# Moving the visits at which batch pairs join the expert loop, with the item tables for the first pairs (JOIN and EARLY)

A Trainium2 kernel in raw Bass, reviewed for correctness before it was run.

## The reference

~~~python
import numpy as np
import jax
import jax.numpy as jnp
def _softmax(x, axis=-1):
    return jax.nn.softmax(x, axis=axis)
def _gelu(x):
    return jax.nn.gelu(x, approximate=True)
def _silu(x):
    return jax.nn.silu(x)
def _sigmoid(x):
    return jax.nn.sigmoid(x)
def _layernorm(x, axis=-1, eps=1e-05):
    m = jnp.mean(x, axis=axis, keepdims=True)
    v = jnp.var(x, axis=axis, keepdims=True)
    return (x - m) / jnp.sqrt(v + eps)
def _scatter_add(tgt, idx, src, axis=0):
    return tgt.at[idx].add(src)
def _segment_sum(src, seg, n):
    return jax.ops.segment_sum(src, seg, n)
kernel_name = 'mk_decoder_postln_d1_seqx_r4_3c8a14'
def setup_inputs(seed: int=0):
    np.random.seed(seed)
    _w = jnp.asarray
    def _rec_inputs():
        import jax
        import jax.numpy as jnp
        _rk = jax.random.key(seed)
        x = -0.0003929 + 0.9999 * jax.random.normal(jax.random.fold_in(_rk, 1), (16, 128, 256), jnp.float32)
        _lenS = 128 - jax.random.randint(jax.random.fold_in(_rk, 7), (16,), 0, max(1, 128 // 4) + 1, jnp.int32)
        _lenS2 = 128 - jax.random.randint(jax.random.fold_in(_rk, 8), (16,), 0, max(1, 128 // 4) + 1, jnp.int32)
        _ctx_1024P = jax.random.normal(jax.random.fold_in(_rk, 11), (16, 16, 256), jnp.float32)
        _ctx_1024c = jax.random.dirichlet(jax.random.fold_in(_rk, 511), 0.3 * jnp.ones((16,), jnp.float32), (16, 128))
        _ctx_1024t = jnp.einsum('bsk,bkd->bsd', _ctx_1024c, _ctx_1024P)
        _ctx_1024t = _ctx_1024t * jax.lax.rsqrt(jnp.mean(jnp.square(_ctx_1024t)) + 1e-12) * 0.953939
        ctx_1024 = 2.81802e-05 + 1.00001 * (_ctx_1024t + 0.3 * jax.random.normal(jax.random.fold_in(_rk, 611), (16, 128, 256), jnp.float32))
        return (x, ctx_1024)
    x, ctx_1024 = _rec_inputs()
    def _L0_attn_setup():
        import jax, jax.numpy as jnp
        import numpy as np
        EMBED = 256
        N_HEAD = 16
        HEAD_DIM = EMBED // N_HEAD
        key = jax.random.key(seed)
        ks = jax.random.split(key, 9)
        def xavier(k, shape, fan_in, fan_out):
            bound = float(np.sqrt(6.0 / (fan_in + fan_out)))
            return jax.random.uniform(k, shape, jnp.float32, -bound, bound)
        x = jax.random.normal(ks[0], (4, 512, EMBED), jnp.float32)
        wq = xavier(ks[1], (N_HEAD, EMBED, HEAD_DIM), EMBED, HEAD_DIM)
        wk = xavier(ks[2], (N_HEAD, EMBED, HEAD_DIM), EMBED, HEAD_DIM)
        wv = xavier(ks[3], (N_HEAD, EMBED, HEAD_DIM), EMBED, HEAD_DIM)
        bq = jnp.zeros((N_HEAD, 1, HEAD_DIM), jnp.float32)
        bk = jnp.zeros((N_HEAD, 1, HEAD_DIM), jnp.float32)
        bv = jnp.zeros((N_HEAD, 1, HEAD_DIM), jnp.float32)
        bnd = 1.0 / float(np.sqrt(EMBED))
        wo = jax.random.uniform(ks[4], (EMBED, EMBED), jnp.float32, -bnd, bnd)
        bo = jax.random.uniform(ks[5], (EMBED,), jnp.float32, -bnd, bnd)
        return {'x': x, 'wq': wq, 'bq': bq, 'wk': wk, 'bk': bk, 'wv': wv, 'bv': bv, 'wo': wo, 'bo': bo}
    _L0_attn_all = _L0_attn_setup()
    _L0_attn_in = {k: v for k, v in _L0_attn_all.items() if k in ('wq', 'bq', 'wk', 'bk', 'wv', 'bv', 'wo', 'bo')}
    del _L0_attn_all
    def _L0_xattn_setup():
        import jax, jax.numpy as jnp
        import numpy as np
        B, T, D = (8, 512, 256)
        key = jax.random.key(seed)
        k1, k2, k3, k4 = jax.random.split(key, 4)
        k = jax.random.normal(k1, (B, T, D), dtype=jnp.float32)
        v = jax.random.normal(k2, (B, T, D), dtype=jnp.float32)
        w = jax.random.uniform(k3, (D,), dtype=jnp.float32, minval=0.0005, maxval=0.008)
        u = 0.1 * jax.random.normal(k4, (D,), dtype=jnp.float32)
        return {'k': k, 'v': v, 'w': w, 'u': u}
    _L0_xattn_all = _L0_xattn_setup()
    _L0_xattn_in = {k: v for k, v in _L0_xattn_all.items() if k in ('w', 'u')}
    del _L0_xattn_all
    def _L0_ffn_setup():
        import jax, jax.numpy as jnp
        import numpy as np
        B, S, H, E, K, F = (4, 512, 256, 8, 128, 1024)
        key = jax.random.key(seed)
        k0, k1, k2, k3 = jax.random.split(key, 4)
        sc = lambda d: 1.0 / np.sqrt(d).astype(np.float32)
        return {'x': jax.random.normal(k0, (B, S, H), jnp.float32), 'Wg': jax.random.normal(k1, (E, H), jnp.float32) * sc(H), 'W1': jax.random.normal(k2, (E, H, F), jnp.float32) * sc(H), 'b1': jnp.zeros((E, F), jnp.float32), 'W2': jax.random.normal(k3, (E, F, H), jnp.float32) * sc(F), 'b2': jnp.zeros((E, H), jnp.float32)}
    _L0_ffn_all = _L0_ffn_setup()
    _L0_ffn_in = {k: v for k, v in _L0_ffn_all.items() if k in ('Wg', 'W1', 'b1', 'W2', 'b2')}
    del _L0_ffn_all
    return {'x': x, 'ctx_1024': ctx_1024, 'L0_attn_wq': _L0_attn_in['wq'], 'L0_attn_bq': _L0_attn_in['bq'], 'L0_attn_wk': _L0_attn_in['wk'], 'L0_attn_bk': _L0_attn_in['bk'], 'L0_attn_wv': _L0_attn_in['wv'], 'L0_attn_bv': _L0_attn_in['bv'], 'L0_attn_wo': _L0_attn_in['wo'], 'L0_attn_bo': _L0_attn_in['bo'], 'L0_xattn_w': _L0_xattn_in['w'], 'L0_xattn_u': _L0_xattn_in['u'], 'L0_ffn_Wg': _L0_ffn_in['Wg'], 'L0_ffn_W1': _L0_ffn_in['W1'], 'L0_ffn_b1': _L0_ffn_in['b1'], 'L0_ffn_W2': _L0_ffn_in['W2'], 'L0_ffn_b2': _L0_ffn_in['b2']}
def reference(x, ctx_1024, L0_attn_wq, L0_attn_bq, L0_attn_wk, L0_attn_bk, L0_attn_wv, L0_attn_bv, L0_attn_wo, L0_attn_bo, L0_xattn_w, L0_xattn_u, L0_ffn_Wg, L0_ffn_W1, L0_ffn_b1, L0_ffn_W2, L0_ffn_b2):
    import jax
    import jax.numpy as jnp
    def _L0_attn_ref(x, wq, bq, wk, bk, wv, bv, wo, bo):
        import jax, jax.numpy as jnp
        import numpy as np
        EMBED = 256
        N_HEAD = 16
        HEAD_DIM = EMBED // N_HEAD
        q = jnp.einsum('bsd,hde->bhse', x, wq) + bq
        k = jnp.einsum('bsd,hde->bhse', x, wk) + bk
        v = jnp.einsum('bsd,hde->bhse', x, wv) + bv
        scale = 1.0 / jnp.sqrt(jnp.asarray(q.shape[-1], q.dtype))
        scores = jax.nn.softmax(jnp.einsum('bhse,bhte->bhst', q, k) * scale, axis=-1)
        att = jnp.einsum('bhst,bhte->bhse', scores, v)
        b, h, s, e = att.shape
        att = att.transpose(0, 2, 1, 3).reshape(b, s, h * e)
        return att @ wo.T + bo
    def _L0_xattn_ref(k, v, w, u):
        import jax, jax.numpy as jnp
        import numpy as np
        B, T, D = (8, 512, 256)
        Tn = k.shape[-2]
        kt = jnp.moveaxis(k, -2, 0)
        vt = jnp.moveaxis(v, -2, 0)
        ed = jnp.exp(-w)
        eg = jnp.exp(w)
        def step(carry, xs):
            A, Bm = carry
            kk, vv, t = xs
            out = A + jnp.exp(u + kk) * (vv * Bm + jnp.maximum(t - 1.0, 0.0))
            inc = jnp.where(t == 0.0, 0.0, 1.0)
            A = ed * A + inc * jnp.exp(kk) * vv
            Bm = eg * Bm + inc * jnp.exp(-kk)
            return ((A, Bm), out)
        A0 = jnp.zeros_like(kt[0])
        B0 = jnp.zeros_like(kt[0])
        ts = jnp.arange(Tn, dtype=k.dtype)
        (_, _), out = jax.lax.scan(step, (A0, B0), (kt, vt, ts))
        return jnp.moveaxis(out, 0, -2)
    def _L0_ffn_ref(x, Wg, W1, b1, W2, b2):
        import jax, jax.numpy as jnp
        import numpy as np
        B, S, H, E, K, F = (4, 512, 256, 8, 128, 1024)
        b, s, h = x.shape
        logits = jnp.einsum('bsh,eh->bse', x, Wg)
        Sm = jnp.swapaxes(jax.nn.softmax(logits, axis=-1), 1, 2)
        G, I = jax.lax.top_k(Sm, K)
        ex = jnp.take_along_axis(x[:, None, :, :], I[..., None], axis=2)
        h1 = jax.nn.gelu(jnp.einsum('bekh,ehf->bekf', ex, W1) + b1[None, :, None, :])
        out = jnp.einsum('bekf,efh->bekh', h1, W2) + b2[None, :, None, :]
        out = G[..., None] * out
        new_x = jnp.zeros_like(x).at[jnp.arange(b)[:, None, None], I].add(out)
        return new_x
    x = _layernorm(x + _L0_attn_ref(x, L0_attn_wq, L0_attn_bq, L0_attn_wk, L0_attn_bk, L0_attn_wv, L0_attn_bv, L0_attn_wo, L0_attn_bo), axis=-1)
    x = _layernorm(x + _L0_xattn_ref(x, ctx_1024, L0_xattn_w, L0_xattn_u), axis=-1)
    x = _layernorm(x + _L0_ffn_ref(x, L0_ffn_Wg, L0_ffn_W1, L0_ffn_b1, L0_ffn_W2, L0_ffn_b2), axis=-1)
    return x
_drawn_inputs = setup_inputs
def setup_inputs(seed=0):
    import zlib
    import numpy as np
    out = dict(_drawn_inputs(seed))
    spreads = {'L0_attn_bq': (0.0, 0.368),
     'L0_attn_bk': (0.0, 0.8),
     'L0_attn_bv': (0.0, 0.276),
     'L0_ffn_b1': (0.0, 0.1),
     'L0_ffn_b2': (0.0, 0.1)}
    factors = {'L0_attn_bo': 2.894}
    for name, (base, spread) in spreads.items():
        noise = np.random.default_rng([zlib.crc32(name.encode()), seed]).standard_normal(out[name].shape)
        drawn = base * np.exp(spread * noise) if base else spread * noise
        out[name] = jnp.asarray(drawn.astype(out[name].dtype))
    for name, factor in factors.items():
        out[name] = (out[name] * factor).astype(out[name].dtype)
    return out
~~~

## The kernel before

This version passed the check below.

Parts that the change does not touch are left out, as marked.

~~~python
import itertools
from contextlib import ExitStack
import concourse.bass as bass
from concourse import mybir
F32 = mybir.dt.float32
F32R = mybir.dt.float32r
F16 = mybir.dt.float16
BF16 = mybir.dt.bfloat16
ALU = mybir.AluOpType
ACT = mybir.ActivationFunctionType
AX_X = mybir.AxisListType.X
P = 128
EPS = 1e-5
def decoder_layer(nc, x, ctx_in, wq, wk, wv, wo, cols, bv, bo, wg, w1, b1, w2, b2, out):
    B, S, D = x.shape
    E, _, F = w1.shape
    H = 16
    DH = D // H
    C = D // P
    HC = H // C
    HQ = HC // 2
    FC = F // P
    G = FC // 2
    PAIR = 2
    NPAIR = B // PAIR
    TOK = PAIR * S
    BOTH = 2 * TOK
    VW = DH + 1
    TWO = 2 * DH
    QUADS = PAIR * C * 2
    UNITS = PAIR * C
    PW = C * F // G
    assert S == P and C == 2 and DH == 16 and BOTH == 512 and NPAIR * PAIR == B
    assert len(JOIN) == NPAIR
    VISITS = JOIN[-1] + E
    KEPT = range(E, JOIN[-2] + E)
    def active(n):
        return [p for p in range(NPAIR) if JOIN[p] <= n < JOIN[p] + E]
    def ring(n):
        return sorted(active(n), key=lambda p: p % 3)
# ... lines 41 to 51 left out
    ITEMS = plan()
    LINE = [item for line in ITEMS for item in line]
    LAST_DOWN = [max(i for i, (kind, m, _) in enumerate(LINE) if kind == "D" and m == n) for n in range(VISITS)]
# ... lines 55 to 64 left out
    def ended(i):
        return [(n, [p for p in range(NPAIR) if n == JOIN[p] + E - 1]) for n in range(VISITS - 1) if LAST_DOWN[n] == i]
    FIRST_UNIT = list(itertools.accumulate((units(n) for n in range(VISITS)), initial=0))
    FIRST_ITEM = list(itertools.accumulate((len(line) for line in ITEMS), initial=0))
    PIECES = FIRST_PIECES + [piece for n in range(VISITS) for k in range(len(ITEMS[n])) for piece in splits(n, k)]
    EVACUATED = list(itertools.accumulate((PAIR * len(active(n)) for n in range(VISITS)), initial=0))
# ... lines 71 to 77 left out
    def places(p):
        if p == 0:
            return {}
        if p <= len(EARLY):
            return EARLY[p - 1]
        return {s: FIRST_ITEM[JOIN[p]] + at for s, at in STEADY.items()}
    AT = [places(p) for p in range(NPAIR)]
    def steps(item):
        return [(p, s) for p in range(NPAIR) for s, at in AT[p].items() if at == item]
    with ExitStack() as ctx:
        def sb(name, shape, dt=F32):
            return ctx.enter_context(nc.sbuf_tensor(name, shape, dt))
        def sem(name):
            return ctx.enter_context(nc.semaphore(name))
# ... lines 92 to 176 left out
        up_two = ctx.enter_context(nc.psum_tensor("up_ps", [P, 2, BOTH], F32))
        down_two = ctx.enter_context(nc.psum_tensor("down_ps", [P, 2, 512], F32))
        bank_two = [ctx.enter_context(nc.psum_tensor(f"bank{i}", [P, 2, 512], F32)) for i in range(2)]
# ... lines 180 to 186 left out
        w_parts = nc.dram_tensor("w_parts", [E, 2, 2, G, P, PW], F32, kind="Internal").ap()
# ... lines 188 to 297 left out
        CONSTS = 7
# ... lines 299 to 344 left out
        def _(sp):
# ... lines 346 to 411 left out
            for n in range(VISITS):
                for k in range(len(ITEMS[n])):
# ... lines 414 to 423 left out
                    for p, s in steps(FIRST_ITEM[n] + k):
                        if s == X_BIAS and second(p):
                            load_x(p + 1)
                        if s == QK and p > 1 and p + 1 < NPAIR:
                            load_x(p + 1)
                        if s == WO and p + 1 < NPAIR:
                            load_ctx(p + 1)
                    for _, left in ended(FIRST_ITEM[n] + k - STORE_AFTER):
# ... lines 432 to 436 left out
        def _(pe):
# ... lines 438 to 528 left out
            def attend(p, s):
                x_ps, k_bank, q_bank, v_bank = head_banks(p)
                if s == X:
# ... lines 532 to 536 left out
                    turn(by_chunk(x_ps), x_in).then_inc(xt_ps, 1)
                if s == QK:
                    if p > 1:
                        pe.wait_ge(ctx_t_ready, p)
# ... lines 541 to 560 left out
                for u in range(UNITS):
# ... lines 562 to 565 left out
                    if s == VALUES[u]:
                        weigh_values(p, u)
                if s == ATT:
                    pe.wait_ge(att_ready, UNITS * (p + 1))
                    turn(by_chunk(bank[2]), att).then_inc(att_t_ps, 1)
                if s == WO:
                    if first(p):
                        pe.wait_ge(proj_ready, 4)
                    pe.wait_ge(att_t_ready, p + 1)
                    project_rows(by_tile(bank[3])[:, 0, :], 3, 0, att_hi, att_lo)
                    project_rows(by_tile(bank[3])[:, 1, :], 3, 1, att_hi, att_lo).then_inc(wo_ps, 1)
                if s == CTX:
                    pe.wait_ge(ctx_loaded, 16 * (p + 1))
                    turn(by_chunk(bank[1]), ctx_sb).then_inc(ctx_t_ps, 1)
                if s == Y1:
                    pe.wait_ge(y1_ready, p + 1)
                    turn(by_chunk(bank[0]), y1).then_inc(y1t_ps, 1)
                if s == BACK:
                    pe.wait_ge(mix_ready, p + 1)
                    for j in range(PAIR):
# ... lines 586 to 635 left out
            def up(n, u):
                unit = FIRST_UNIT[n] + u
                if u == 0:
                    for p in active(n):
                        if JOIN[p] == n and n > 0:
                            pe.wait_ge(x2t_ready, C * (p + 1))
                    if n == 0:
# ... lines 643 to 697 left out
            for p, s in FIRST_PE:
# ... lines 699 to 703 left out
                if (p, s) == (0, V):
                    idle_products(bank[3], 3)
                if (p, s) == (0, W_3):
                    idle_products(bank[3], 6)
                if (p, s) == (0, CTX):
                    idle_products(bank[3], 4)
                if (p, s) == (1, V):
                    pe.wait_ge(ctx_t_ready, 1)
                    idle_products(bank[1], 22)
                if (p, s) == (0, BACK):
                    idle_products(bank[1], 14)
            for n in range(VISITS):
# ... lines 716 to 727 left out
        def _(act):
# ... lines 729 to 734 left out
            def attend(p, s):
# ... lines 736 to 739 left out
                for c in range(C):
                    if s == K_COPY:
                        copy_k(p, c)
                    if s == Q_COPY or s == K_COPY and first(p):
                        copy_q(p, c)
                    if s == DIAGONAL[c] and second(p):
# ... lines 746 to 749 left out
                for u in range(UNITS):
# ... lines 751 to 770 left out
                    if s == TURN[u] and not by_dma(p):
                        for i in range(2):
# ... lines 773 to 776 left out
                            nc.scalar.activation(pt_hi[:, u % 2, i], by_head(turned(p, u)[i]), ACT.Copy).then_inc(pt_hi_ready, 1)
                if s == ATT:
                    act.wait_ge(att_t_ps, p + 1)
                    nc.scalar.activation(att_hi[:], by_chunk(bank[2]), ACT.Copy).then_inc(att_hi_ready, 1)
                if s == CTX:
                    act.wait_ge(ctx_t_ps, p + 1)
                    nc.scalar.activation(ctx_t[:], by_cjt(bank[1]), ACT.Copy).then_inc(ctx_t_ready, 1)
                if s == XEXP:
                    act.wait_ge(y1t_ps, p + 1)
                    k = by_cjt(bank[0])
# ... lines 787 to 841 left out
            for p, s in FIRST_ACT:
                if s == R_TURN:
                    nc.scalar.activation(spare[:], ones[:, 0:1], ACT.Gelu_apprx_tanh)
                attend(p, s)
# ... lines 846 to 889 left out
        def _(dve):
# ... lines 891 to 926 left out
            def attend(p, s):
                x_ps, _, _, v_bank = head_banks(p)
                if s == X_LOW:
                    dve.wait_ge(xt_hi_ready, p + 1)
                    low(xt_lo[:], by_chunk(x_ps), xt_hi[:]).then_inc(xt_ready, 1)
                for c in range(C):
                    if s == (K_LOW if not first(p) else (K_LOW, K_LOW_1)[c]):
                        low_k(p, c)
                    if s == (Q_LOW if not first(p) else (Q_LOW, Q_LOW_1)[c]):
                        low_q(p, c)
                    if s == DIAGONAL[c] and not second(p):
                        diagonal(p, c)
                if s == V_ADD:
                    if first(p):
                        dve.wait_ge(bv_loaded, 16)
# ... lines 942 to 945 left out
                for u in range(UNITS):
# ... lines 947 to 973 left out
                    if s == VALUES[u]:
# ... lines 975 to 981 left out
                        nc.vector.tensor_tensor(att[:, j, c * P:(c + 1) * P].rearrange("p (h e) -> p h e", h=HC), rows[:, :, 0:DH],
                                                inv_sum[:, u, :].rearrange("p (h a) -> p h a", a=1).to_broadcast([P, HC, DH]),
                                                ALU.mult).then_inc(att_ready, 1)
                if s == ATT:
                    dve.wait_ge(att_hi_ready, p + 1)
                    low(att_lo[:], by_chunk(bank[2]), att_hi[:]).then_inc(att_t_ready, 1)
                if s == WO:
                    dve.wait_ge(wo_ps, p + 1)
                    dve.wait_ge(x_bo_ready, p + 1)
                    nc.vector.tensor_tensor(y1[:], by_tile(bank[3]), x_bo[:], ALU.add).then_inc(y1_sum, 1)
                    dve.wait_ge(y1_sum, p + 1)
                    moments_of([y1[:, j] for j in range(PAIR)], 0, ln1_step, p)
                if s == NORM1:
                    tiles = [y1[:, j] for j in range(PAIR)]
                    norm(tiles, tiles, 0, ln1_rstd, p).then_inc(y1_ready, 1)
# ... lines 997 to 1018 left out
                if s == RECUR[3]:
                    dve.wait_ge(xa_step, 6 * p + 6)
                    nc.vector.tensor_tensor(mix, mix, scan_a[:], ALU.add).then_inc(mix_ready, 1)
                if s == BACK:
                    dve.wait_ge(x2_ps, p + 1)
                    nc.vector.tensor_tensor(y1[:], by_tile(bank[0]), y1[:], ALU.add).then_inc(x2_sum, 1)
                    dve.wait_ge(x2_sum, p + 1)
                    moments_of([y1[:, j] for j in range(PAIR)], 1, ln2_step, p)
                if s == NORM2:
                    norm([y1[:, j] for j in range(PAIR)], [x2_all[:, p % 2, j] for j in range(PAIR)], 1, ln2_rstd, p).then_inc(x2_ready, 1)
            def over_experts(v):
                return v[:].rearrange("p (t a) -> p t a", a=1).to_broadcast([P, PAIR, E])
            def route(b, part):
                if part == 0:
                    if second(b):
                        dve.wait_ge(x2t_hi_ready, C * (b + 1))
                        low(x2t_lo[:, :, b % 3, :], by_chunk(bank[0]), x2t_hi[:, :, b % 3, :]).then_inc(x2t_ready, C)
                    for c in range(0 if second(b) else C):
                        dve.wait_ge(x2t_hi_ready, C * b + (c + 1))
                        low(x2t_lo[:, c, b % 3, :], bank[c][:, 0:TOK], x2t_hi[:, c, b % 3, :]).then_inc(x2t_ready, 1)
                if part == 2:
                    dve.wait_ge(logits_ps, b + 1)
                    halves = logits_bank(b)[:, 0:PAIR * 2 * E].rearrange("p (t k e) -> p t e k", t=PAIR, k=2)
                    nc.vector.tensor_reduce(logits[:], halves, AX_X, ALU.add).then_inc(route_step, 1)
                    dve.wait_ge(route_step, 5 * b + 1)
                    nc.vector.tensor_reduce(route_max[:], logits[:], AX_X, ALU.max, negate=True).then_inc(route_step, 1)
                    dve.wait_ge(route_step, 5 * b + 2)
                    nc.vector.tensor_tensor(logits[:], logits[:], over_experts(route_max), ALU.add).then_inc(route_step, 1)
                if part == 3:
                    dve.wait_ge(route_exp, b + 1)
                    nc.vector.tensor_reduce(route_sum[:], route_exps[:], AX_X, ALU.add).then_inc(route_step, 1)
                    dve.wait_ge(route_step, 5 * b + 4)
                    nc.vector.reciprocal(route_inv[:], route_sum[:]).then_inc(route_step, 1)
                    dve.wait_ge(route_step, 5 * b + 5)
                    nc.vector.tensor_tensor(gate[:, b % 3], route_exps[:], over_experts(route_inv), ALU.mult).then_inc(gate_ready, 1)
                    dve.wait_ge(gate_ready, 2 * b + 1)
                    if b > 0:
                        dve.wait_ge(gate_t_ps, b)
                    nc.vector.tensor_copy(gate_all[:, :, 0], gate[:, b % 3])
                    nc.vector.tensor_copy(gate_all[:, :, 2], gate[:, b % 3]).then_inc(gate_ready, 1)
                    dve.wait_ge(gate_ready, 2 * b + 2)
                    low(gate_all[:, :, 1], gate[:, b % 3], gate_all[:, :, 0]).then_inc(gate_all_ready, 1)
                if part == 5:
                    dve.wait_ge(b2_ps, b + 1)
                    nc.vector.tensor_tensor(x2_all[:, b % 2], by_tile(gate_banks(b)[1]), x2_all[:, b % 2], ALU.add).then_inc(x2_biased, 1)
            def hidden_lo(n, u):
                unit = FIRST_UNIT[n] + u
                dve.wait_ge(h_hi_ready, unit + 1)
                low(h_lo[:, unit % HALF, :], h_all[:, unit % HALL, :], h_hi[:, unit % HALF, :]).then_inc(h_ready, 1)
            def add_expert(n):
                dve.wait_ge(down_done, FIRST_UNIT[n + 1])
                for a, p in enumerate(ring(n)):
                    if n == JOIN[p]:
                        dve.wait_ge(x2_biased, p + 1)
                        if p >= 2:
                            dve.wait_ge(stored, 16 * (p - 1))
                    for t in range(PAIR):
                        nc.vector.scalar_tensor_tensor(out=acc[:, p % 2, t, :], in0=by_tile(down_ps[down_banks(n)[a]])[:, t, :],
                                                       scalar=gate[:, p % 3, t, n % E:n % E + 1],
                                                       in1=x2_all[:, p % 2, t, :] if n == JOIN[p] else acc[:, p % 2, t, :],
                                                       op0=ALU.mult, op1=ALU.add).then_inc(added, 1)
            def split_lo(n, i, q):
                m = sequence(n, i, q)
                dve.wait_ge((w1_hi_ready, w2_hi_ready)[i], G * turn_of(n) + q + 1)
                low(piece((w1_lo, w2_lo)[i], i, q), raw(m, i), piece((w1_hi, w2_hi)[i], i, q))\
                    .then_inc((w1_ready, w2_ready)[i], 1)
            def finish(p, part):
                tiles = [acc[:, p % 2, t] for t in range(PAIR)]
                if part == 0:
                    dve.wait_ge(added, EVACUATED[JOIN[p] + E])
                    moments_of(tiles, 2, ln3_step, p)
                else:
                    norm(tiles, tiles, 2, ln3_rstd, p).then_inc(out_ready, 1)
            def split_projection(i):
                dve.wait_ge(proj_hi_ready, PROJECTIONS.index(i) + 1)
                nc.vector.scalar_tensor_tensor(out=proj_lo[:, i], in0=projections[:, i], scalar=PROJ_SCALE[i],
                                               in1=proj_hi[:, i].bitcast(F32), op0=ALU.mult, op1=ALU.subtract).then_inc(proj_ready, 1)
            nc.vector.memset(ones[:], 1.0).then_inc(dve_setup, 1)
            nc.vector.memset(inc_a[:, :, :, 0:2], 0.0)
            nc.vector.memset(inc_b[:, :, :, 0:2], 0.0)
            nc.vector.memset(v_hi[:, :, :, DH:VW], 1.0)
            nc.vector.memset(v_mid[:, :, :, DH:VW], 0.0)
            nc.vector.memset(v_lo[:, :, :, DH:VW], 0.0)
            dve.wait_ge(dve_setup, 1)
            nc.vector.tensor_tensor_scan(ramp[:], ones[:], ones[:], 0.0, ALU.mult, ALU.add).then_inc(dve_setup, 1)
            dve.wait_ge(dve_setup, 2)
            nc.vector.tensor_scalar(ramp[:], ramp[:], -2.0, 0.0, ALU.add, ALU.max)
            dve.wait_ge(masks_made, MASKS)
            nc.vector.tensor_reduce(parity[:], head_mask[:].rearrange("p (g a) -> p a g", a=2), AX_X, ALU.add).then_inc(parity_ready, 1)
            dve.wait_ge(parity_ready, 1)
            split_projection(PROJECTIONS[0])
            attend(0, X_LOW)
            for i in PROJECTIONS[1:]:
                split_projection(i)
            for p, s in FIRST_DVE:
                attend(p, s)
                if first(p) and s == SETUP_AT:
                    dve.wait_ge(act_setup, 3)
                    dve.wait_ge(masks_made, MASKS + 2)
                    low(wg_both[:, :, 1, :], wg_raw[:], wg_both[:, :, 0, :])
                    nc.vector.tensor_scalar(b2_raw[:], b2_raw[:], third[:, 0:1], None, ALU.mult)
                    nc.vector.tensor_scalar(third[:, 1:2], third[:, 0:1], -2.0, 1.0, ALU.mult, ALU.add).then_inc(dve_setup, 1)
                    dve.wait_ge(dve_setup, DVE_SETUP - 1)
                    nc.vector.scalar_tensor_tensor(out=b2_all[:], in0=b2_hi[:].bitcast(F32), scalar=third[:, 1:2], in1=b2_raw[:],
                                                   op0=ALU.mult, op1=ALU.add).then_inc(dve_setup, 1)
                if s in ROUTE:
                    route(p, ROUTE.index(s))
            for n in range(VISITS):
                for k in range(len(ITEMS[n])):
                    for done, left in ended(FIRST_ITEM[n] + k - 1):
                        add_expert(done)
                        for p in left:
                            finish(p, 0)
                    for unit in up_before(FIRST_ITEM[n] + k):
                        hidden_lo(*unit)
                    for part in FIRST_ROUTE.get(FIRST_ITEM[n] + k, []):
                        route(0, part)
                    for p, s in steps(FIRST_ITEM[n] + k):
                        attend(p, s)
                        if s in ROUTE:
                            route(p, ROUTE.index(s))
                    for visit, i, q in splits(n, k):
                        split_lo(visit, i, q)
                    for _, left in ended(FIRST_ITEM[n] + k - NORM3_AFTER):
                        for p in left:
                            finish(p, 1)
            add_expert(VISITS - 1)
            finish(NPAIR - 1, 0)
            finish(NPAIR - 1, 1)
        @block.gpsimd
        def _(pool):
            def root(which, tiles, step, eps_done, rstd_done, base):
                pool.wait_ge(step, 2 * base + 2)
                nc.gpsimd.tensor_tensor(var_eps[:, which, 0:tiles], moments[:, which, 0:tiles, 1], eps_row[:, 0:tiles],
                                        ALU.add).then_inc(eps_done, 1)
                pool.wait_ge(eps_done, base + 1)
                nc.gpsimd.tensor_tensor(rstd[:, which, 0:tiles], var_eps[:, which, 0:tiles], power[:, 0:tiles],
                                        ALU.pow).then_inc(rstd_done, 1)
            def attend(p, s):
                if s == X_BIAS:
                    pool.wait_ge(x_loaded, 16 * (p + 1))
                    if not first(p):
                        pool.wait_ge(y1_sum, p)
                    for j in range(PAIR):
                        i = nc.gpsimd.tensor_tensor(x_bo[:, j], x_in[:, j], bo_all[:], ALU.add)
                    i.then_inc(x_bo_ready, 1)
                if s == WO:
                    root(0, PAIR, ln1_step, ln1_eps, ln1_rstd, p)
                if s == V_SPLIT:
                    if second(p):
                        pool.wait_ge(x2t_ready, C)
                    pool.wait_ge(v_step, 5 * p + 1)
                    nc.gpsimd.tensor_copy(v_hi[:, :, :, 0:DH], values_by_head(v_all)).then_inc(v_step, 1)
                    pool.wait_ge(v_step, 5 * p + 2)
                    nc.gpsimd.tensor_tensor(values_by_head(v_all), values_by_head(v_all), v_hi[:, :, :, 0:DH], ALU.subtract).then_inc(v_step, 1)
                    pool.wait_ge(v_step, 5 * p + 3)
                    nc.gpsimd.tensor_copy(v_mid[:, :, :, 0:DH], values_by_head(v_all)).then_inc(v_step, 1)
                    pool.wait_ge(v_step, 5 * p + 4)
                    nc.gpsimd.tensor_tensor(v_lo[:, :, :, 0:DH], values_by_head(v_all), v_mid[:, :, :, 0:DH], ALU.subtract).then_inc(v_step, 1)
                if s == BACK:
                    root(1, PAIR, ln2_step, ln2_eps, ln2_rstd, p)
            def split_lo(n, i, q):
                m = sequence(n, i, q)
                pool.wait_ge((w1_hi_ready, w2_hi_ready)[i], G * n + q + 1)
                nc.gpsimd.tensor_tensor(piece((w1_lo, w2_lo)[i], i, q), raw(m, i), piece((w1_hi, w2_hi)[i], i, q).bitcast(F32),
                                        ALU.subtract).then_inc((w1_ready, w2_ready)[i], 1)
            def finish(b):
                root(2, PAIR, ln3_step, ln3_eps, ln3_rstd, b)
            nc.gpsimd.memset(ident[:], 0.0).then_inc(masks_made, 1)
            nc.gpsimd.memset(head_mask[:], 1.0).then_inc(masks_made, 1)
            nc.gpsimd.memset(power[:], -0.5)
            nc.gpsimd.memset(eps_row[:], EPS).then_inc(masks_made, 1)
            pool.wait_ge(masks_made, 3)
            nc.gpsimd.affine_select(out=ident[:], in_=ident[:], compare_op=ALU.not_equal, fill=1.0,
                                    base=0, pattern=[[-1, P]], channel_multiplier=1).then_inc(masks_made, 1)
            nc.gpsimd.affine_select(out=head_mask[:], in_=head_mask[:], compare_op=ALU.is_ge, fill=0.0,
                                    base=0, pattern=[[-DH, HC]], channel_multiplier=1).then_inc(masks_made, 1)
            pool.wait_ge(masks_made, 5)
            nc.gpsimd.affine_select(out=head_mask[:], in_=head_mask[:], compare_op=ALU.is_ge, fill=0.0,
                                    base=DH - 1, pattern=[[DH, HC]], channel_multiplier=-1).then_inc(masks_made, 1)
            nc.gpsimd.memset(third[:], 1.0).then_inc(masks_made, 1)
            pool.wait_ge(masks_made, 7)
            nc.gpsimd.affine_select(out=third[:], in_=third[:], compare_op=ALU.is_ge, fill=0.0,
                                    base=-2 * E, pattern=[[0, 2]], channel_multiplier=1).then_inc(masks_made, 1)
            pool.wait_ge(consts_loaded, 16 * CONSTS)
            for p, s in FIRST_POOL:
                attend(p, s)
                for i, q in FIRST_SPLIT_LOW.get((p, s), []):
                    split_lo(0, i, q)
            for n in range(VISITS):
                for k in range(len(ITEMS[n])):
                    for _, left in ended(FIRST_ITEM[n] + k - 1):
                        for p in left:
                            finish(p)
                    for p, s in steps(FIRST_ITEM[n] + k):
                        attend(p, s)
            finish(NPAIR - 1)
(X, X_LOW, X_BIAS, QK, K_COPY, Q_COPY, K_LOW, Q_LOW, DIAG_0, DIAG_1, V, V_ADD, V_SPLIT,
 S_0, S_1, S_2, S_3, M_0, M_1, M_2, M_3, E_0, E_1, E_2, E_3, T_0, T_1, T_2, T_3, W_0, W_1, W_2, W_3,
 ATT, CTX, WO, NORM1, Y1, XEXP, REC_0, REC_1, REC_2, REC_3, BACK, NORM2,
 R_TURN, R_LOGITS, R_MAX, R_GATE, R_GATE_T, R_BIAS, K_LOW_1, Q_LOW_1) = range(53)
DIAGONAL = (DIAG_0, DIAG_1)
SCORES, SHIFT = (S_0, S_1, S_2, S_3), (M_0, M_1, M_2, M_3)
EXPS, TURN, VALUES = (E_0, E_1, E_2, E_3), (T_0, T_1, T_2, T_3), (W_0, W_1, W_2, W_3)
RECUR = (REC_0, REC_1, REC_2, REC_3)
BY_TABLE = (E_0, E_1, E_2, E_3, XEXP, R_GATE)
ROUTE = (R_TURN, R_LOGITS, R_MAX, R_GATE, R_GATE_T, R_BIAS)
JOIN = (0, 5, 9, 13, 17, 21, 25, 29)
STEADY = {X: -66, X_LOW: -65, X_BIAS: -65, QK: -63, K_COPY: -63, Q_COPY: -63, K_LOW: -62, DIAG_0: -62, Q_LOW: -61, V: -60,
          V_ADD: -59, V_SPLIT: -58, S_0: -57, M_0: -57, S_1: -57, M_1: -57, DIAG_1: -53, E_0: -52, E_1: -52, T_0: -50, T_1: -48,
          S_2: -43, S_3: -43, M_2: -42, M_3: -41, E_2: -38, E_3: -38, T_2: -36, W_0: -36, W_1: -35, T_3: -34, W_2: -30, W_3: -27,
          ATT: -24, CTX: -23, WO: -21, NORM1: -19, Y1: -18, XEXP: -18, REC_0: -18, REC_1: -16, REC_2: -14, REC_3: -13,
          BACK: -9, NORM2: -7, R_TURN: -5, R_LOGITS: -3, R_MAX: -2, R_GATE: 0, R_GATE_T: 3, R_BIAS: 5}
EARLY = [
    {E_0: 3, E_1: 3, X_BIAS: 6, T_0: 7, T_1: 8, W_0: 10, W_1: 11, S_2: 13, M_2: 13, S_3: 13, M_3: 13, E_2: 15, E_3: 15, T_2: 17, T_3: 18, W_2: 20, W_3: 21,
     ATT: 22, CTX: 22, WO: 23, NORM1: 25, Y1: 26, XEXP: 26, REC_0: 27, REC_1: 28, REC_2: 29, REC_3: 29, BACK: 31, NORM2: 32, R_TURN: 34,
     R_LOGITS: 36, R_MAX: 37, R_GATE: 41, R_GATE_T: 45, R_BIAS: 47},
    {X: 25, X_LOW: 26, X_BIAS: 27, QK: 29, K_COPY: 29, Q_COPY: 29, K_LOW: 30, Q_LOW: 32, DIAG_0: 33, V: 32, V_ADD: 35, V_SPLIT: 36,
     S_0: 38, M_0: 38, S_1: 38, M_1: 38, DIAG_1: 40, E_0: 41, E_1: 41, T_0: 43, T_1: 45, S_2: 49, M_2: 49, S_3: 49, M_3: 50, W_0: 54, E_2: 54, E_3: 54, W_1: 55, T_2: 56,
     T_3: 58, W_2: 62, W_3: 65, ATT: 68, CTX: 69, WO: 71, NORM1: 73, Y1: 76, XEXP: 76, REC_0: 76, REC_1: 77, REC_2: 79,
     REC_3: 80, BACK: 84, NORM2: 85, R_TURN: 87, R_LOGITS: 89, R_MAX: 90, R_GATE: 91, R_GATE_T: 95, R_BIAS: 97}]
LAG = 3
HALL, HALF, RAW = 3, 4, 12
NORM3_AFTER, STORE_AFTER = 3, 5
FIRST_PIECES = [(0, 0, 0), (0, 0, 1), (0, 0, 2), (0, 0, 3), (0, 1, 0), (0, 1, 1), (0, 1, 2)]
FREE_FIRST = {0: [(0, 1, 3)], 1: [(1, 0, 0)], 2: [(1, 0, 1)], 3: [(1, 0, 2)]}
FREE = [[{0: [(0, 0, 3)], 1: [(1, 0, 0)], 2: [(0, 1, 0)], 3: [(0, 1, 1)], 4: [(1, 0, 1)], 5: [(0, 1, 2)], 6: [(1, 0, 2)],
          7: [(0, 1, 3)]},
         {0: [(0, 0, 3)], 2: [(0, 1, 0)], 3: [(0, 1, 1)], 4: [(1, 0, 0)], 5: [(0, 1, 2)], 7: [(0, 1, 3)], 8: [(1, 0, 1)],
          11: [(1, 1, 0)], 12: [(1, 0, 2)], 15: [(1, 1, 1)], 16: [(1, 0, 3)]}],
        [{1: [(1, 0, 0)], 2: [(0, 1, 2)], 3: [(1, 0, 1)], 5: [(1, 0, 2)], 6: [(0, 1, 3)]},
         {2: [(0, 1, 2)], 3: [(1, 0, 0)], 6: [(0, 1, 3)], 7: [(1, 0, 1)], 10: [(1, 1, 0)], 11: [(1, 0, 2)], 14: [(1, 1, 1)],
          15: [(1, 0, 3)]}]]
FIRST_PE = ([(0, s) for s in (X, QK, V, S_0, S_1, S_2, S_3, T_0, T_1, W_0, T_2, W_1, T_3, W_2)]
            + [(1, X), (0, W_3), (0, ATT), (0, CTX), (0, WO), (1, QK), (0, Y1), (1, V), (0, BACK), (1, S_0), (1, S_1), (0, R_TURN)])
FIRST_ACT = ([(0, s) for s in (K_COPY, V, E_0, E_1, T_0, E_2, T_1, E_3, T_2, T_3)]
             + [(1, X), (0, ATT), (0, CTX), (1, K_COPY), (0, XEXP), (1, Q_COPY), (1, DIAG_0), (1, DIAG_1), (0, R_TURN)])
FIRST_DVE = ([(0, s) for s in (K_LOW, DIAG_0, Q_LOW, K_LOW_1, Q_LOW_1, DIAG_1, V_ADD, M_0, M_1, M_2, M_3, T_0, T_1, W_0, W_1, T_2, T_3, W_2)]
             + [(0, W_3), (1, X_LOW), (0, ATT), (0, WO), (0, NORM1), (1, K_LOW), (0, REC_0), (0, REC_1), (0, REC_2), (0, REC_3), (1, V_ADD),
                (0, BACK), (1, Q_LOW), (0, NORM2), (0, R_TURN), (1, M_0), (1, M_1)])
FIRST_POOL = [(0, V_SPLIT), (0, X_BIAS), (0, WO), (0, BACK), (1, V_SPLIT)]
FIRST_ROUTE = {0: [1], 1: [2], 3: [3], 8: [4], 10: [5]}
FIRST_SPLIT = {(0, V): [(0, 0), (0, 1), (0, 2)], (0, E_1): [(0, 3), (1, 0)], (0, CTX): [(1, 1), (1, 2)]}
FIRST_SPLIT_LOW = {(0, X_BIAS): [(0, 0), (0, 1), (0, 2), (0, 3), (1, 0), (1, 1), (1, 2)]}
SETUP_AT = ATT
DIRECT = 1
PROJECTIONS = (1, 0, 2, 3)
PROJ_SCALE = (0.25, 1.0, 1.0, 1.0)
MASKS = 6
DVE_SETUP = 4
def kernel(**inputs):
    import numpy as _np
    import concourse.bacc as _bacc
    from concourse.bass_utils import run_bass_kernel_spmd as _run
    a = {k.replace("L0_", ""): _np.asarray(v) for k, v in inputs.items()}
    D = a["x"].shape[2]
    E, F = a["ffn_b1"].shape
    by_in = lambda w: w.transpose(1, 0, 2).reshape(D, D)
    laid = {
        "x": a["x"], "ctx": a["ctx_1024"],
        "wq": by_in(a["attn_wq"]), "wk": by_in(a["attn_wk"]), "wv": by_in(a["attn_wv"]), "wo": a["attn_wo"].T,
        "cols": _np.stack([a[k].reshape(D // 128, 128).T for k in ("attn_bq", "attn_bk", "xattn_w", "xattn_u")], axis=1),
        "bv": a["attn_bv"].reshape(D), "bo": a["attn_bo"],
        "wg": a["ffn_Wg"].T.reshape(D // 128, 128, E),
        "w1": a["ffn_W1"],
        "b1": a["ffn_b1"].reshape(E, F // 128, 128).transpose(2, 0, 1).reshape(128, E * F // 128),
        "w2": a["ffn_W2"], "b2": a["ffn_b2"],
    }
    nc = _bacc.Bacc("TRN2", target_bir_lowering=False, num_devices=1)
    arrays, args = {}, []
    for name, v in laid.items():
        arrays[f"in_{name}_dram"] = _np.ascontiguousarray(v)
        args.append(nc.dram_tensor(f"in_{name}_dram", v.shape, mybir.dt.from_np(v.dtype), kind="ExternalInput").ap())
    out = nc.dram_tensor("out_dram", a["x"].shape, F32, kind="ExternalOutput").ap()
    decoder_layer(nc, *args, out)
    return _run(nc, [arrays], core_ids=[0]).results[0]["out_dram"]
~~~

## The change

The kernel streams the eight experts' weights in visits. Each pair of batches joins at `JOIN[p]` and stays for eight visits, while the attention and routing steps of later pairs are slotted between the up and down products. The change lets pair 1 join one visit later, at 6 rather than 5, and moves all later pairs by one visit. Pair 1's attention steps are spread over the longer lead-in, and pair 2's table moves back by eight items, the length of a visit with one pair. The aim is to give the first pairs' attention more expert work to hide under.

~~~diff
--- before.py
+++ after.py
@@ -1222,22 +1222,23 @@
 EXPS, TURN, VALUES = (E_0, E_1, E_2, E_3), (T_0, T_1, T_2, T_3), (W_0, W_1, W_2, W_3)
 RECUR = (REC_0, REC_1, REC_2, REC_3)
 BY_TABLE = (E_0, E_1, E_2, E_3, XEXP, R_GATE)
 ROUTE = (R_TURN, R_LOGITS, R_MAX, R_GATE, R_GATE_T, R_BIAS)
-JOIN = (0, 5, 9, 13, 17, 21, 25, 29)
+JOIN = (0, 6, 10, 14, 18, 22, 26, 30)
 STEADY = {X: -66, X_LOW: -65, X_BIAS: -65, QK: -63, K_COPY: -63, Q_COPY: -63, K_LOW: -62, DIAG_0: -62, Q_LOW: -61, V: -60,
           V_ADD: -59, V_SPLIT: -58, S_0: -57, M_0: -57, S_1: -57, M_1: -57, DIAG_1: -53, E_0: -52, E_1: -52, T_0: -50, T_1: -48,
           S_2: -43, S_3: -43, M_2: -42, M_3: -41, E_2: -38, E_3: -38, T_2: -36, W_0: -36, W_1: -35, T_3: -34, W_2: -30, W_3: -27,
           ATT: -24, CTX: -23, WO: -21, NORM1: -19, Y1: -18, XEXP: -18, REC_0: -18, REC_1: -16, REC_2: -14, REC_3: -13,
           BACK: -9, NORM2: -7, R_TURN: -5, R_LOGITS: -3, R_MAX: -2, R_GATE: 0, R_GATE_T: 3, R_BIAS: 5}
 EARLY = [
-    {E_0: 3, E_1: 3, X_BIAS: 6, T_0: 7, T_1: 8, W_0: 10, W_1: 11, S_2: 13, M_2: 13, S_3: 13, M_3: 13, E_2: 15, E_3: 15, T_2: 17, T_3: 18, W_2: 20, W_3: 21,
-     ATT: 22, CTX: 22, WO: 23, NORM1: 25, Y1: 26, XEXP: 26, REC_0: 27, REC_1: 28, REC_2: 29, REC_3: 29, BACK: 31, NORM2: 32, R_TURN: 34,
-     R_LOGITS: 36, R_MAX: 37, R_GATE: 41, R_GATE_T: 45, R_BIAS: 47},
-    {X: 25, X_LOW: 26, X_BIAS: 27, QK: 29, K_COPY: 29, Q_COPY: 29, K_LOW: 30, Q_LOW: 32, DIAG_0: 33, V: 32, V_ADD: 35, V_SPLIT: 36,
-     S_0: 38, M_0: 38, S_1: 38, M_1: 38, DIAG_1: 40, E_0: 41, E_1: 41, T_0: 43, T_1: 45, S_2: 49, M_2: 49, S_3: 49, M_3: 50, W_0: 54, E_2: 54, E_3: 54, W_1: 55, T_2: 56,
-     T_3: 58, W_2: 62, W_3: 65, ATT: 68, CTX: 69, WO: 71, NORM1: 73, Y1: 76, XEXP: 76, REC_0: 76, REC_1: 77, REC_2: 79,
-     REC_3: 80, BACK: 84, NORM2: 85, R_TURN: 87, R_LOGITS: 89, R_MAX: 90, R_GATE: 91, R_GATE_T: 95, R_BIAS: 97}]
+    {E_0: 3, E_1: 3, X_BIAS: 7, T_0: 8, T_1: 9, W_0: 12, W_1: 13, S_2: 15, M_2: 15, S_3: 15, M_3: 15, E_2: 18, E_3: 18, T_2: 20, T_3:
+     21, W_2: 24, W_3: 25, ATT: 27, CTX: 27, WO: 28, NORM1: 30, Y1: 32, XEXP: 32, REC_0: 33, REC_1: 34, REC_2: 35, REC_3: 35, BACK: 38,
+     NORM2: 39, R_TURN: 42, R_LOGITS: 44, R_MAX: 45, R_GATE: 49, R_GATE_T: 53, R_BIAS: 55},
+    {X: 33, X_LOW: 34, X_BIAS: 35, QK: 37, K_COPY: 37, Q_COPY: 37, K_LOW: 38, Q_LOW: 40, DIAG_0: 41, V: 40, V_ADD: 43, V_SPLIT: 44,
+     S_0: 46, M_0: 46, S_1: 46, M_1: 46, DIAG_1: 48, E_0: 49, E_1: 49, T_0: 51, T_1: 53, S_2: 57, M_2: 57, S_3: 57, M_3: 58, W_0: 62,
+     E_2: 62, E_3: 62, W_1: 63, T_2: 64, T_3: 66, W_2: 70, W_3: 73, ATT: 76, CTX: 77, WO: 79, NORM1: 81, Y1: 84, XEXP: 84, REC_0: 84,
+     REC_1: 85, REC_2: 87, REC_3: 88, BACK: 92, NORM2: 93, R_TURN: 95, R_LOGITS: 97, R_MAX: 98, R_GATE: 99, R_GATE_T: 103, R_BIAS:
+     105}]
 LAG = 3
 HALL, HALF, RAW = 3, 4, 12
 NORM3_AFTER, STORE_AFTER = 3, 5
 FIRST_PIECES = [(0, 0, 0), (0, 0, 1), (0, 0, 2), (0, 0, 3), (0, 1, 0), (0, 1, 1), (0, 1, 2)]
~~~

## The check

The check is the build for the chip, then a run in the instruction-level simulator with its race detector on. The run must end, and the outputs must be finite and agree with the reference within bounds. The ways it can end:

A. it passes
B. a data race: two accesses to the same memory (SBUF, PSUM or DRAM) that nothing orders, a PSUM bank conflict among them
C. a semaphore race: a wait that different increments can meet, or an increment or clear that is not ordered with a wait and can change what the wait sees
D. deadlock or hang: instructions wait on each other for ever, whether the build finds the cycle, the simulator stops, or the run times out
E. NaN or inf turns up in an output or on the way
F. wrong values: finite, but they differ from the reference by more than the check allows
G. a read of memory that was never written or still holds another tile's data, or an access out of bounds
H. the build refuses the kernel: no space, an operand or instruction that the hardware rules do not allow, or a check of the builder such as low-precision accumulation
I. the chip stops the program with an error

## The review, before the run

**Expert coverage.** With `JOIN = (0, 6, 10, …, 30)`, each pair still sees eight consecutive visits, and `n % E` visits every expert once. `VISITS` becomes 38 and `KEPT` becomes `range(8, 34)`. No more than two pairs are active at once: p0 on 0–7, p1 on 6–13, p2 on 10–17. Indexing by `p % 2` and `p % 3` stays distinct. Safe.

**Accumulation and stores.** `EVACUATED`, `LAST_DOWN` and `FIRST_UNIT` are computed from `active(n)`. `add_expert` waits on `x2_biased` and `stored` by pair, not by visit. Safe.

**Pair 1 (EARLY[0]).** The order of its own steps is unchanged. The keys of `FREE_FIRST` and `FREE` suggest these item counts:
- 4 for visit 0
- 8 for one pair after one pair
- 17 for two after one
- 16 for two after two
- 7 for one after two

On those counts `FIRST_ITEM[5]` was 4 + 4·8 = 36 and `FIRST_ITEM[6]` is now 44. `R_TURN` moves from 34 to 42, two items before the join in both versions. Safe.

**Pair 1 against pair 2.** X(2) now follows Y1(1): 33 against 32, where it was 25 against 26. Y1 writes `bank[0]` with only a `y1_ready` wait. X(2) ran just before it in the passing version, so X's bank should be a different one. K_LOW(2) and BACK(1) now share item 38 and `steps` puts pair 1 first. PE reaches BACK at the same item, after `mix_ready` from REC_3 at 35. No cycle there.

**Pair 2 (EARLY[1]).** Every entry moved by exactly +8, so the start of pair 2's join visit must also have moved by 8.
- Before: visits 0–4 single, 5–7 double, 8 single. 4 + 4·8 + 17 + 2·16 + 7 = 92 = `FIRST_ITEM[9]`.
- After: visits 0–5 single, 6–7 double, 8–9 single. 4 + 5·8 + 17 + 16 + 7 + 8 = 92 = `FIRST_ITEM[10]`.

The start has not moved. Pair 1 joins one visit later, which turns a double visit into a single one and cancels the added visit. In both versions pair 0's eight experts and four of pair 1's come before the join. The old table confirms 92: R_TURN 87, R_LOGITS 89, R_MAX 90, WO 71 and W_3 65 are exactly STEADY's −5, −3, −2, −21 and −27.

The new table puts BACK at 92, NORM2 at 93 and R_TURN at 95, after the join visit begins. At the first up product of visit 10, around item 92, PE executes:

`if JOIN[p] == n and n > 0: pe.wait_ge(x2t_ready, C * (p + 1))`

For p = 2 this needs `x2t_ready` ≥ 6. Pairs 0 and 1 supply only 4. The last two come from DVE's `route(2, 0)`, one `low(...).then_inc(x2t_ready, 1)` per chunk. Each waits for `x2t_hi_ready`, ACT's copy of the transposed x2 in `bank[c]`.

PE makes that transpose at its R_TURN step, item 95. This is later in the same PE stream than the wait. An engine runs its own stream and meets the others only through semaphores (the Trainium skill, "Trainium Architecture — The Big Picture"), so nothing can overtake the wait. PE waits for DVE, DVE for ACT, and ACT for PE. An offset of one or two items in the hidden `plan()` would not close the gap of three.

**Other doubts.** Visit 9 is now a kept visit with one pair following a visit with one pair, a `FREE[0][0]` case not met before among kept visits. Pair 3 still uses STEADY from 157, so X(3) at 91 precedes BACK(2) at 92. Either could expose a race, but the lines shown give no unordered access before PE stops.

**Numerics, shapes, space.** Untouched.

The place that deserves the least trust is the second `EARLY` table, with R_TURN at 95 against a visit that begins at 92.

A 2%, B 4%, C 1%, D 90%, E 0.5%, F 1%, G 0.5%, H 0.5%, I 0.5%
Forecast: D

## The result

The version deadlocked.

~~~text
DeadlockException: Deadlock detected!
simulate(): machine quiescent with 19 timeline(s) still parked — deadlock:
  core 0 I-10147: parked on SemWait { wait: SyncWait { sync_type: semaphore, id: 217, ant_name: Some("up_done"), wait_mode: sem_ge_imm, wait_value: Some(49), wait_reg: None }, receive_overhead_ns: 4 }
  core 0 I-12502: parked on SemWait { wait: SyncWait { sync_type: semaphore, id: 162, ant_name: Some("x2_ps"), wait_mode: sem_ge_imm, wait_value: Some(3), wait_reg: None }, receive_overhead_ns: 7 }
  core 0 I-12504: parked on DeviceAcquire { device: Engine { engine: DVE, component: WAIT_STAGE }, role: OTHER, parts: DeviceParts { mask: 65535, mode: 0 } }
  core 0 I-12505: parked on DeviceAcquire { device: Engine { engine: DVE, component: WAIT_STAGE }, role: OTHER, parts: DeviceParts { mask: 65535, mode: 0 } }
  core 0 I-12507: parked on DeviceAcquire { device: Engine { engine: DVE, component: WAIT_STAGE }, role: OTHER, parts: DeviceParts { mask: 65535, mode: 0 } }
  core 0 I-12508: parked on DeviceAcquire { device: Engine { engine: DVE, component: WAIT_STAGE }, role: OTHER, parts: DeviceParts { mask: 65535, mode: 0 } }
  core 0 I-12510: parked on DeviceAcquire { device: Engine { engine: DVE, component: WAIT_STAGE }, role: OTHER, parts: DeviceParts { mask: 65535, mode: 0 } }
  core 0 I-12512: parked on DeviceAcquire { device: Engine { engine: DVE, component: WAIT_STAGE }, role: OTHER, parts: DeviceParts { mask: 65535, mode: 0 } }
  core 0 I-12514: parked on DeviceAcquire { device: Engine { engine: DVE, component: WAIT_STAGE }, role: OTHER, parts: DeviceParts { mask: 65535, mode: 0 } }
  core 0 I-12515: parked on DeviceAcquire { device: Engine { engine: DVE, component: WAIT_STAGE }, role: OTHER, parts: DeviceParts { mask: 65535, mode: 0 } }
  core 0 I-12523: parked on DeviceAcquire { device: Engine { engine: DVE, component: ISSUE_QUEUE }, role: OTHER, parts: DeviceParts { mask: 65535, mode: 0 } }
  core 0 I-14108: parked on SemWait { wait: SyncWait { sync_type: semaphore, id: 164, ant_name: Some("ln2_step"), wait_mode: sem_ge_imm, wait_value: Some(6), wait_reg: None }, receive_overhead_ns: 35 }
  core 0 I-14110: parked on DeviceAcquire { device: Engine { engine: Pool, component: WAIT_STAGE }, role: OTHER, parts: DeviceParts { mask: 65535, mode: 0 } }
  core 0 I-14112: parked on DeviceAcquire { device: Engine { engine: Pool, component: WAIT_STAGE }, role: OTHER, parts: DeviceParts { mask: 65535, mode: 0 } }
  core 0 I-3453: parked on SemWait { wait: SyncWait { sync_type: semaph
~~~

## The repair

A later version passed the same check. Against the failing version:

~~~diff
--- before.py
+++ after.py
@@ -1228,22 +1228,21 @@
           V_ADD: -59, V_SPLIT: -58, S_0: -57, M_0: -57, S_1: -57, M_1: -57, DIAG_1: -53, E_0: -52, E_1: -52, T_0: -50, T_1: -48,
           S_2: -43, S_3: -43, M_2: -42, M_3: -41, E_2: -38, E_3: -38, T_2: -36, W_0: -36, W_1: -35, T_3: -34, W_2: -30, W_3: -27,
           ATT: -24, CTX: -23, WO: -21, NORM1: -19, Y1: -18, XEXP: -18, REC_0: -18, REC_1: -16, REC_2: -14, REC_3: -13,
           BACK: -9, NORM2: -7, R_TURN: -5, R_LOGITS: -3, R_MAX: -2, R_GATE: 0, R_GATE_T: 3, R_BIAS: 5}
 EARLY = [
     {E_0: 3, E_1: 3, X_BIAS: 7, T_0: 8, T_1: 9, W_0: 12, W_1: 13, S_2: 15, M_2: 15, S_3: 15, M_3: 15, E_2: 18, E_3: 18, T_2: 20, T_3:
      21, W_2: 24, W_3: 25, ATT: 27, CTX: 27, WO: 28, NORM1: 30, Y1: 32, XEXP: 32, REC_0: 33, REC_1: 34, REC_2: 35, REC_3: 35, BACK: 38,
      NORM2: 39, R_TURN: 42, R_LOGITS: 44, R_MAX: 45, R_GATE: 49, R_GATE_T: 53, R_BIAS: 55},
     {X: 33, X_LOW: 34, X_BIAS: 35, QK: 37, K_COPY: 37, Q_COPY: 37, K_LOW: 38, Q_LOW: 40, DIAG_0: 41, V: 40, V_ADD: 43, V_SPLIT: 44,
-     S_0: 46, M_0: 46, S_1: 46, M_1: 46, DIAG_1: 48, E_0: 49, E_1: 49, T_0: 51, T_1: 53, S_2: 57, M_2: 57, S_3: 57, M_3: 58, W_0: 62,
-     E_2: 62, E_3: 62, W_1: 63, T_2: 64, T_3: 66, W_2: 70, W_3: 73, ATT: 76, CTX: 77, WO: 79, NORM1: 81, Y1: 84, XEXP: 84, REC_0: 84,
-     REC_1: 85, REC_2: 87, REC_3: 88, BACK: 92, NORM2: 93, R_TURN: 95, R_LOGITS: 97, R_MAX: 98, R_GATE: 99, R_GATE_T: 103, R_BIAS:
-     105}]
+     S_0: 46, M_0: 46, S_1: 46, M_1: 46, DIAG_1: 48, E_0: 49, E_1: 49, T_0: 51, T_1: 53, S_2: 56, M_2: 56, S_3: 56, M_3: 57, W_0: 60,
+     E_2: 60, E_3: 60, W_1: 61, T_2: 62, T_3: 64, W_2: 67, W_3: 69, ATT: 71, CTX: 72, WO: 73, NORM1: 75, Y1: 77, XEXP: 77, REC_0: 77,
+     REC_1: 78, REC_2: 79, REC_3: 80, BACK: 84, NORM2: 85, R_TURN: 87, R_LOGITS: 89, R_MAX: 90, R_GATE: 91, R_GATE_T: 95, R_BIAS: 97}]
 LAG = 3
 HALL, HALF, RAW = 3, 4, 12
 NORM3_AFTER, STORE_AFTER = 3, 5
 FIRST_PIECES = [(0, 0, 0), (0, 0, 1), (0, 0, 2), (0, 0, 3), (0, 1, 0), (0, 1, 1), (0, 1, 2)]
 FREE_FIRST = {0: [(0, 1, 3)], 1: [(1, 0, 0)], 2: [(1, 0, 1)], 3: [(1, 0, 2)]}
 FREE = [[{0: [(0, 0, 3)], 1: [(1, 0, 0)], 2: [(0, 1, 0)], 3: [(0, 1, 1)], 4: [(1, 0, 1)], 5: [(0, 1, 2)], 6: [(1, 0, 2)],
           7: [(0, 1, 3)]},
          {0: [(0, 0, 3)], 2: [(0, 1, 0)], 3: [(0, 1, 1)], 4: [(1, 0, 0)], 5: [(0, 1, 2)], 7: [(0, 1, 3)], 8: [(1, 0, 1)],
           11: [(1, 1, 0)], 12: [(1, 0, 2)], 15: [(1, 1, 1)], 16: [(1, 0, 3)]}],
~~~

## Why

`places(p)` treats the tables in two ways. For pairs 3 to 7, `STEADY` is added to `FIRST_ITEM[JOIN[p]]`, so it follows the join. For pairs 1 and 2, `return EARLY[p - 1]` hands back absolute item numbers, which have to be re-counted by hand when `JOIN` changes.

`plan()` is left out, so the item counts are inferred from the keys of `FREE_FIRST` and `FREE`: 4 for visit 0, 8 for one pair after one, 17 for two after one, 16 for two after two, 7 for one after two.

- Pair 1's join moved from 4 + 4·8 = 36 to 4 + 5·8 = 44. The routing end of its table moved with it, `R_TURN` from 34 to 42.
- Pair 2's join was at 4 + 4·8 + 17 + 2·16 + 7 = 92. It is now at 4 + 5·8 + 17 + 16 + 7 + 8 = 92, so it did not move.

The second `EARLY` table was nevertheless moved by +8 throughout. That put BACK at 92, NORM2 at 93 and R_TURN at 95, where the passing version had 84, 85 and 87.

In PE order, `up(10, 0)` comes first and holds `pe.wait_ge(x2t_ready, C * (p + 1))`, which is 6 for p = 2. Pairs 0 and 1 give 4. The last two increments come from DVE's `route(2, 0)`, which DVE reaches only after its BACK(2). BACK(2) on DVE opens with `dve.wait_ge(x2_ps, p + 1)`, value 3. PE serves that at its own BACK(2), which lies behind the `x2t_ready` wait. PE waits for DVE and DVE waits for PE.

The message agrees:

- DVE is parked on `x2_ps` at 3, with its later instructions queued behind it.
- Pool's `ln2_step` at 6 is 2·2 + 2, the wait of `root(1, ...)` at BACK(2). It depends on the moments DVE takes after that same `x2_ps` wait.
- The `up_done` wait for 49 fits too. With four units in a single-pair visit and eight in a double one, visits 0–9 make 6·4 + 2·8 + 2·4 = 48, so the 49th is the first unit of visit 10. `units` is left out, so 4 and 8 are inferred from the item counts.

The repair edits only the second `EARLY` table. BACK 84, NORM2 85, R_TURN 87 and the routing steps through R_BIAS 97 return to their old values. PE therefore reaches R_TURN(2) five items before visit 10 begins. The entries from S_2 to REC_3 are pulled in, and REC_3, now at 80, again precedes BACK. X to T_1 keep the +8. No wait is weakened, so this cures the order. `JOIN` and pair 1's table stay as in the failing version and the run passes, so neither was at fault by itself.

Three things are not settled. The message is cut off before any line that names PE's own wait. PE's loop over items is left out, so that `up` precedes the attention steps there is read from DVE's missing `x2_ps`. No run shows whether pulling in fewer of the middle entries would have been enough. Moving BACK, NORM2 and the routing steps alone would not: REC_3 would stay at 88, behind BACK at 84 in DVE's order, while PE's BACK waits for the `mix_ready` that REC_3 gives.

## On a chip

It would hang on a chip too. The cycle lies in the engines' own instruction order and their semaphore waits, and the Trainium skill's page "Debugging Trainium Hangs" names an unsatisfiable set of dependencies or waits as a cause of kernel hangs. No run on a chip is shown.

## The review in hindsight

The forecast was right and so was its cause. The deciding step was to compute where the join visit begins in both versions: "92 = `FIRST_ITEM[9]`" and "92 = `FIRST_ITEM[10]`". That showed a +8 shift with nothing to justify it. Checking the old table against STEADY's −5, −3 and −2 secured the count.

One real flaw lies in the drawing of the cycle. The review closed it at R_TURN, item 95, through ACT: "PE waits for DVE, DVE for ACT, and ACT for PE." The tool shows DVE stopped earlier, at BACK(2) on `x2_ps` 3. It never reached `route(2, 0)`, so PE and DVE alone make the ring. The review had noted BACK at 92 but did not ask what DVE waits for there. The printed lines `dve.wait_ge(x2_ps, p + 1)` and the DVE order of BACK before `route` would have shown it.

## What to carry to other kernels

When a schedule mixes offsets relative to an event with absolute positions, recompute the event's position in both versions before accepting a uniform shift of the absolute ones. Here one pair's join moved by eight items and the next pair's did not move at all. For each wait at such an event, find every producer step and check that nothing ahead of it in its own engine's order needs, directly or through other engines, work that lies behind that wait, above all where the waiting engine must itself run one of those steps later.
